# Edge-weight staging and wait granularity in the gather, scale and segment-sum pipeline

A Trainium2 kernel in raw Bass, reviewed for correctness before it was run.

## The reference

~~~python
import numpy as np
import jax
import jax.numpy as jnp
def _softmax(x, axis=-1):
    return jax.nn.softmax(x, axis=axis)
def _gelu(x):
    return jax.nn.gelu(x, approximate=True)
def _silu(x):
    return jax.nn.silu(x)
def _sigmoid(x):
    return jax.nn.sigmoid(x)
def _layernorm(x, axis=-1, eps=1e-05):
    m = jnp.mean(x, axis=axis, keepdims=True)
    v = jnp.var(x, axis=axis, keepdims=True)
    return (x - m) / jnp.sqrt(v + eps)
def _scatter_add(tgt, idx, src, axis=0):
    return tgt.at[idx].add(src)
def _segment_sum(src, seg, n):
    return jax.ops.segment_sum(src, seg, n)
kernel_name = 'mk_gnn_resnorm_d1_gnn_r8_74b01e'
def setup_inputs(seed: int=0):
    np.random.seed(seed)
    _w = jnp.asarray
    def _rec_inputs():
        import jax
        import jax.numpy as jnp
        _gk = jax.random.key(seed)
        x = -8.776e-05 + 1 * jax.random.normal(jax.random.fold_in(_gk, 1), (6250, 256), jnp.float32)
        src = jax.random.randint(jax.random.fold_in(_gk, 2), (100000,), 0, 6250, jnp.int32)
        dst = jax.random.randint(jax.random.fold_in(_gk, 3), (100000,), 0, 6250, jnp.int32)
        _o = jnp.argsort(dst, stable=True)
        src = src[_o]
        dst = dst[_o]
        edge_type_16 = jax.random.randint(jax.random.fold_in(_gk, 12), (100000,), 0, 16, jnp.int32)
        edge_weight1 = jax.random.uniform(jax.random.fold_in(_gk, 13), (100000, 1), jnp.float32, 0.0, 0.999998)
        return (x, src, dst, edge_type_16, edge_weight1)
    x, src, dst, edge_type_16, edge_weight1 = _rec_inputs()
    def _L0_gnn_setup():
        import jax, jax.numpy as jnp
        import numpy as np
        N_NODES = 2500
        N_EDGES = 40000
        NUM_RELS = 16
        IN_FEAT = 256
        OUT_FEAT = 256
        key = jax.random.key(seed)
        k_h, k_w, k_n, k_s, k_d, k_r = jax.random.split(key, 6)
        h = jax.random.normal(k_h, (N_NODES, IN_FEAT), dtype=jnp.float32)
        weight = jax.random.normal(k_w, (NUM_RELS, IN_FEAT, OUT_FEAT), dtype=jnp.float32)
        norm = jax.random.uniform(k_n, (N_EDGES, 1), dtype=jnp.float32)
        src = jax.random.randint(k_s, (N_EDGES,), 0, N_NODES, dtype=jnp.int32)
        dst = jax.random.randint(k_d, (N_EDGES,), 0, N_NODES, dtype=jnp.int32)
        rel_type = jax.random.randint(k_r, (N_EDGES,), 0, NUM_RELS, dtype=jnp.int32)
        return {'h': h, 'weight': weight, 'norm': norm, 'src': src, 'dst': dst, 'rel_type': rel_type}
    _L0_gnn_all = _L0_gnn_setup()
    _L0_gnn_in = {k: v for k, v in _L0_gnn_all.items() if k in ('weight',)}
    del _L0_gnn_all
    return {'x': x, 'src': src, 'dst': dst, 'edge_type_16': edge_type_16, 'edge_weight1': edge_weight1, 'L0_gnn_weight': _L0_gnn_in['weight']}
def reference(x, src, dst, edge_type_16, edge_weight1, L0_gnn_weight):
    import jax
    import jax.numpy as jnp
    def _L0_gnn_ref(h, weight, norm, src, dst, rel_type):
        import jax, jax.numpy as jnp
        import numpy as np
        N_NODES = 2500
        N_EDGES = 40000
        NUM_RELS = 16
        IN_FEAT = 256
        OUT_FEAT = 256
        transformed = jnp.einsum('ni,rio->rno', h, weight)
        msg = transformed[rel_type, src] * norm
        out = jax.ops.segment_sum(msg, dst, num_segments=h.shape[0])
        return out
    x = _layernorm(x + _L0_gnn_ref(x, L0_gnn_weight, edge_weight1, src, dst, edge_type_16), axis=-1)
    return x
_drawn_inputs = setup_inputs
def setup_inputs(seed=0):
    import zlib
    import numpy as np
    out = dict(_drawn_inputs(seed))
    spreads = {}
    factors = {}
    for name, (base, spread) in spreads.items():
        noise = np.random.default_rng([zlib.crc32(name.encode()), seed]).standard_normal(out[name].shape)
        drawn = base * np.exp(spread * noise) if base else spread * noise
        out[name] = jnp.asarray(drawn.astype(out[name].dtype))
    for name, factor in factors.items():
        out[name] = (out[name] * factor).astype(out[name].dtype)
    return out
~~~

## The kernel before

This version passed the check below.

~~~python
import concourse.bass as bass
from concourse import mybir
from contextlib import ExitStack
P = 128
EPS = 1e-5
def resnorm_gnn(nc, x_cols, weight, src_lanes, rel_lanes, dst_lanes, norm_lanes,
                dst_groups, out):
    f32, f32r, i32 = mybir.dt.float32, mybir.dt.float32r, mybir.dt.int32
    ALU, ACT, AX = mybir.AluOpType, mybir.ActivationFunctionType, mybir.AxisListType
    NODES, F = out.shape
    RELS = 2 * weight.shape[0]
    TILES = x_cols.shape[1] // P
    HALVES = F // P
    PAIRS = RELS // 2
    CHUNKS = src_lanes.shape[1]
    GROUP = 8
    HALF_GROUP = GROUP // 2
    GROUPS = CHUNKS // GROUP
    SLOTS = 2 * GROUP
    BATCH = 4
    BATCHES = TILES // BATCH
    ROW = RELS * F
    LAST = NODES - (TILES - 1) * P
    assert TILES % (2 * BATCH) == 1 and GROUPS % 2 == 0
    table = nc.dram_tensor("table", [TILES * P * RELS, F], f32).ap()
    first_dram = nc.dram_tensor("first_dram", [GROUPS, 1], i32).ap()
    further_dram = nc.dram_tensor("further_dram", [GROUPS, 1], i32).ap()
    table_tiles = table.rearrange("(t p r) f -> t p (r f)", p=P, r=RELS)
    xc = x_cols.rearrange("(h p) n -> p h n", p=P)
    ctx = ExitStack()
    with ctx:
        def sb(name, shape, dt):
            return ctx.enter_context(nc.sbuf_tensor(name, shape, dt))
        def sem(name):
            return ctx.enter_context(nc.semaphore(name))
        stage = sb("stage", [P, 2, ROW], f32)
        w_raw = stage[:, :, :].rearrange("p a (k h n) -> p (a k) h n", h=HALVES, n=2 * F)
        rows = stage[:, :, :].rearrange("p a (s f) -> p (a s) f", f=F)
        w_split = sb("w_split", [P, 2, PAIRS, HALVES, 2 * F], f32r)
        msg = w_split[:, :, :, :, :].rearrange("p a k h (two f) -> p a (k h two) f", two=2)
        onehot = sb("onehot", [P, GROUP, P], f32r)
        x_raw = sb("x_raw", [P, 2, HALVES, P], f32)
        x_split = sb("x_split", [P, 2, 2, HALVES, P], f32r)
        acc = sb("acc", [P, HALVES, (TILES + 1) * P], f32)
        src_sb = sb("src_sb", [P, CHUNKS], i32)
        rel_sb = sb("rel_sb", [P, CHUNKS], i32)
        row_sb = sb("row_sb", [P, CHUNKS], i32)
        dst_sb = sb("dst_sb", [P, CHUNKS], i32)
        dst_off = sb("dst_off", [P, CHUNKS], f32)
        norm_sb = sb("norm_sb", [P, CHUNKS], f32)
        dst_rel = sb("dst_rel", [P, GROUP], f32)
        row_now = sb("row_now", [P, SLOTS], i32)
        lane = sb("lane", [P, P], f32)
        window_base = sb("window_base", [P, TILES], f32)
        ident = sb("ident", [P, P], f32)
        first_all = sb("first_all", [P, GROUPS], i32)
        dst_g = sb("dst_g", [GROUPS, GROUP * P], i32)
        span = sb("span", [GROUPS, 3], i32)
        further_col = sb("further_col", [GROUPS, 1], i32)
        further = sb("further", [1, GROUPS], i32)
        stats = sb("stats", [P, 2, BATCH, 6], f32)
        mean_var = sb("mean_var", [P, 2, BATCH, 2], f32)
        std = sb("std", [P, 2, BATCH], f32)
        rstd = sb("rstd", [P, 2, BATCH], f32)
        shift = sb("shift", [P, 2, BATCH], f32)
        out_sb = rows[:, 0:2 * BATCH, :]
        eps = sb("eps", [P, 1], f32)
        psum = ctx.enter_context(nc.psum_tensor("psum", [P, PAIRS, 2 * F], f32))
        bank = [psum[:, k, :] for k in range(PAIRS)]
        w_in = [sem(f"w_in{k}") for k in range(PAIRS)]
        x_in = [sem("x_in0"), sem("x_in1")]
        w_hi_done, w_lo_done = sem("w_hi_done"), sem("w_lo_done")
        x_hi_done, x_lo_done = sem("x_hi_done"), sem("x_lo_done")
        bank_done = sem("bank_done")
        evac_act, evac_dve = sem("evac_act"), sem("evac_dve")
        stored = [sem("stored0"), sem("stored1")]
        edges_in, acc_in = sem("edges_in"), sem("acc_in")
        consts, span_done, span_out, ranges_in = sem("consts"), sem("span_done"), sem("span_out"), sem("ranges_in")
        ident_zero, acc_tail, dst_off_done = sem("ident_zero"), sem("acc_tail"), sem("dst_off_done")
        rows_named, row_now_done = sem("rows_named"), sem("row_now_done")
        gathered = [sem(f"gathered{s}") for s in range(SLOTS)]
        pool_passed = sem("pool_passed")
        hi_done, lo_done = sem("hi_done"), sem("lo_done")
        dst_rel_done = sem("dst_rel_done")
        onehot_first, onehot_more = sem("onehot_first"), sem("onehot_more")
        sum_first, sum_more = sem("sum_first"), sem("sum_more")
        all_added = sem("all_added")
        acc_done, turned = sem("acc_done"), sem("turned")
        stats_done, aggr_done, std_done, rstd_done = sem("stats_done"), sem("aggr_done"), sem("std_done"), sem("rstd_done")
        shift_done, stats_seen = sem("shift_done"), sem("stats_seen")
        norm_dve, norm_act = sem("norm_dve"), sem("norm_act")
        out_done = [sem("out_done0"), sem("out_done1")]
        block = ctx.enter_context(nc.Block())
        def col(t, i, n=1):
            return t[:, bass.ds(i, n)]
        @block.sync
        def _(sp):
            def load_x(n, b):
                sp.dma_start(x_raw[:, b], xc[:, :, bass.ds(n * P, P)]).then_inc(x_in[b], 16)
            def store(n, b):
                sp.wait_ge(evac_act, (PAIRS // 2) * (n + 1))
                sp.wait_ge(evac_dve, (PAIRS // 2) * (n + 1))
                sp.dma_start(table_tiles[bass.ds(n, 1)].rearrange("a p n -> (a p) n"),
                             stage[:, b]).then_inc(stored[b], 16)
            load_x(0, 0)
            for k in range(PAIRS):
                sp.dma_start(w_raw[:, k].rearrange("p h n -> p (h n)"), weight[k]).then_inc(w_in[k], 16)
                if k == 0:
                    load_x(1, 1)
            sp.dma_start(acc[:, :, 0:TILES * P], xc).then_inc(acc_in, 16)
            sp.wait_ge(x_lo_done, 1)
            load_x(2, 0)
            store(0, 0)
            with sp.Fori(0, TILES // 2 - 1) as i:
                for b in (1, 0):
                    n = 2 * i + 2 - b
                    sp.wait_ge(x_lo_done, n + 1)
                    load_x(n + 2, b)
                    store(n, b)
            for n, b in ((TILES - 2, 1), (TILES - 1, 0)):
                store(n, b)
            sp.wait_ge(span_done, 4)
            sp.dma_start(first_dram[:, :], span[:, 0:1]).then_inc(span_out, 16)
            sp.dma_start(further_dram[:, :], further_col[:, :]).then_inc(span_out, 16)
            sp.wait_ge(span_out, 32)
            sp.dma_start(first_all[:, :], first_dram.rearrange("g a -> a g").to_broadcast([P, GROUPS])).then_inc(ranges_in, 16)
            sp.dma_start(further[:, :], further_dram.rearrange("g a -> a g")).then_inc(ranges_in, 16)
            def store_out(q, b):
                sp.wait_ge(norm_dve, (BATCH // 2) * (q + 1))
                sp.wait_ge(norm_act, (BATCH // 2) * (q + 1))
                sp.dma_start(out[bass.ds(q * BATCH * P, BATCH * P), :].rearrange("(t p) f -> p t f", p=P),
                             out_sb[:, b * BATCH:(b + 1) * BATCH, :]).then_inc(out_done[b], 16)
            with sp.Fori(0, BATCHES // 2) as i:
                store_out(2 * i, 0)
                store_out(2 * i + 1, 1)
            sp.wait_ge(norm_dve, (BATCH // 2) * BATCHES + 1)
            sp.dma_start(out[(TILES - 1) * P:NODES, :], out_sb[0:LAST, 0, :]).then_inc(out_done[0], 16)
            sp.wait_ge(out_done[0], 16 * (BATCHES // 2 + 1))
            sp.wait_ge(out_done[1], 16 * (BATCHES // 2))
        @block.gpsimd
        def _(pool):
            pool.iota(lane[:, :], pattern=[[1, P]], base=0, channel_multiplier=0,
                      allow_small_or_imprecise_dtypes=True).then_inc(consts, 1)
            pool.iota(window_base[:, :], pattern=[[P, TILES]], base=0, channel_multiplier=0,
                      allow_small_or_imprecise_dtypes=True).then_inc(consts, 1)
            pool.memset(eps[:, :], EPS).then_inc(consts, 1)
            pool.memset(acc[:, :, TILES * P:], 0.0).then_inc(acc_tail, 1)
            pool.memset(ident[:, :], 0.0).then_inc(ident_zero, 1)
            pool.wait_ge(ident_zero, 1)
            pool.affine_select(out=ident[:, :], in_=ident[:, :], compare_op=ALU.not_equal, fill=1.0, base=0,
                               pattern=[[-1, P]], channel_multiplier=1).then_inc(consts, 1)
            def gather(g, b):
                pool.wait_ge(row_now_done, g + 1)
                pool.sem_inc(pool_passed, 1)
                for j in range(GROUP):
                    s = b * GROUP + j
                    pool.indirect_dma_start(
                        out=rows[:, s, :], out_offset=None, in_=table[:, :],
                        in_offset=bass.IndirectOffsetOnAxis(ap=row_now[:, s:s + 1], axis=0),
                    ).then_inc(gathered[s], 16)
            pool.wait_ge(stored[0], 16 * (TILES // 2 + 1))
            pool.wait_ge(stored[1], 16 * (TILES // 2))
            gather(0, 0)
            gather(1, 1)
            with nc.Fori(0, (GROUPS - 2) // 4, engines=[pool.engine], hint_back_edge=True) as i:
                for u in range(4):
                    gather(4 * i + 2 + u, u % 2)
        @block.scalar
        def _(act):
            for dst_t, src_t in ((src_sb, src_lanes), (rel_sb, rel_lanes), (dst_sb, dst_lanes), (norm_sb, norm_lanes)):
                act.dma_start(dst_t[:, :], src_t[:, :]).then_inc(edges_in, 16)
            act.dma_start(dst_g[:, :], dst_groups[:, :]).then_inc(edges_in, 16)
            for k in range(PAIRS):
                act.wait_ge(w_in[k], 16)
                nc.scalar.activation(w_split[:, 0, k], w_raw[:, k], ACT.Copy).then_inc(w_hi_done, 1)
            def evacuate(n, b, uses):
                if uses is not None:
                    act.wait_ge(stored[b], 16 * uses)
                for k in range(0, PAIRS, 2):
                    act.wait_ge(bank_done, PAIRS * n + k + 1)
                    nc.scalar.activation(stage[:, b, k * 2 * F:(k + 1) * 2 * F], bank[k],
                                         ACT.Copy).then_inc(evac_act, 1)
            act.wait_ge(w_lo_done, PAIRS)
            evacuate(0, 0, None)
            evacuate(1, 1, None)
            evacuate(2, 0, 1)
            with act.Fori(1, TILES // 2) as i:
                evacuate(2 * i + 1, 1, i)
                evacuate(2 * i + 2, 0, i + 1)
            def name_rows(g, b):
                act.copy(row_now[:, b * GROUP:(b + 1) * GROUP], col(row_sb, g * GROUP, GROUP)).then_inc(row_now_done, 1)
            act.wait_ge(rows_named, 1)
            name_rows(0, 0)
            def scale(g, b, uses, more, first=False):
                if not first:
                    act.wait_ge(onehot_first, g)
                for j in range(GROUP):
                    s = b * GROUP + j
                    if more and j == HALF_GROUP:
                        if not first:
                            act.wait_ge(lo_done, GROUP * g)
                        name_rows(g + 1, 1 - b)
                    act.wait_ge(gathered[s], 16 * (uses + 1))
                    nc.scalar.activation(msg[:, 0, s, :], rows[:, s, :], ACT.Copy,
                                         scale=col(norm_sb, g * GROUP + j)).then_inc(hi_done, 1)
            scale(0, 0, 0, True, first=True)
            scale(1, 1, 0, True)
            with act.Fori(1, GROUPS // 2 - 1) as i:
                scale(2 * i, 0, i, True)
                scale(2 * i + 1, 1, i, True)
            scale(GROUPS - 2, 0, GROUPS // 2 - 1, True)
            scale(GROUPS - 1, 1, GROUPS // 2 - 1, False)
            def normalise(q, b, uses, tiles):
                act.wait_ge(aggr_done, q * BATCH + tiles)
                nc.scalar.activation(std[:, b, 0:tiles], mean_var[:, b, 0:tiles, 1], ACT.Sqrt,
                                     bias=eps[:, 0:1]).then_inc(std_done, 1)
                if tiles == 1:
                    return
                if uses is not None:
                    act.wait_ge(out_done[b], 16 * uses)
                act.wait_ge(shift_done, q + 1)
                for t in range(1, BATCH, 2):
                    nc.scalar.activation(out_sb[:, b * BATCH + t, :], bank[b * BATCH + t][:, 0:F], ACT.Identity,
                                         bias=shift[:, b, t:t + 1], scale=rstd[:, b, t:t + 1]).then_inc(norm_act, 1)
            normalise(0, 0, None, BATCH)
            normalise(1, 1, None, BATCH)
            with act.Fori(1, BATCHES // 2) as i:
                normalise(2 * i, 0, i, BATCH)
                normalise(2 * i + 1, 1, i, BATCH)
            normalise(BATCHES, 0, BATCHES // 2, 1)
        @block.vector
        def _(dve):
            def split_x(n, b, uses):
                dve.wait_ge(x_in[b], 16 * (uses + 1))
                nc.vector.tensor_copy(x_split[:, b, 0], x_raw[:, b]).then_inc(x_hi_done, 1)
                dve.wait_ge(x_hi_done, n + 1)
                nc.vector.tensor_tensor(x_split[:, b, 1], x_raw[:, b], x_split[:, b, 0].bitcast(f32),
                                        ALU.subtract).then_inc(x_lo_done, 1)
            def evacuate(n, b, uses):
                if uses is not None:
                    dve.wait_ge(stored[b], 16 * uses)
                for k in range(1, PAIRS, 2):
                    dve.wait_ge(bank_done, PAIRS * n + k + 1)
                    nc.vector.tensor_copy(stage[:, b, k * 2 * F:(k + 1) * 2 * F],
                                          bank[k]).then_inc(evac_dve, 1)
            split_x(0, 0, 0)
            for k in range(PAIRS):
                dve.wait_ge(w_hi_done, k + 1)
                nc.vector.tensor_tensor(w_split[:, 1, k], w_raw[:, k], w_split[:, 0, k].bitcast(f32),
                                        ALU.subtract).then_inc(w_lo_done, 1)
            split_x(1, 1, 0)
            dve.wait_ge(w_lo_done, PAIRS)
            evacuate(0, 0, None)
            dve.wait_ge(edges_in, 16 * 5)
            nc.vector.scalar_tensor_tensor(out=row_sb[:, :], in0=src_sb[:, :], scalar=float(RELS),
                                           in1=rel_sb[:, :], op0=ALU.mult, op1=ALU.add).then_inc(rows_named, 1)
            nc.vector.tensor_reduce(span[:, 0:1], dst_g[:, :], AX.X, ALU.min).then_inc(span_done, 1)
            nc.vector.tensor_reduce(span[:, 1:2], dst_g[:, :], AX.X, ALU.max).then_inc(span_done, 1)
            dve.wait_ge(span_done, 2)
            nc.vector.tensor_tensor(span[:, 2:3], span[:, 1:2], span[:, 0:1], ALU.subtract).then_inc(span_done, 1)
            dve.wait_ge(span_done, 3)
            nc.vector.tensor_single_scalar(further_col[:, :], span[:, 2:3], P.bit_length() - 1,
                                           ALU.arith_shift_right).then_inc(span_done, 1)
            def tile_step(n, b, i, uses):
                dve.wait_ge(bank_done, PAIRS * n)
                split_x(n + 1, 1 - b, i + 1)
                evacuate(n, b, uses)
            tile_step(1, 1, 0, None)
            tile_step(2, 0, 0, 1)
            with dve.Fori(1, TILES // 2 - 1) as i:
                tile_step(2 * i + 1, 1, i, i)
                tile_step(2 * i + 2, 0, i, i + 1)
            n = TILES - 2
            dve.wait_ge(bank_done, PAIRS * n)
            split_x(n + 1, 0, TILES // 2)
            evacuate(n, 1, TILES // 2 - 1)
            evacuate(n + 1, 0, TILES // 2)
            more = dve.alloc_register("dve_more")
            dve.reg_mov(more, 0)
            def lane_is(offsets, opened):
                nc.vector.tensor_tensor(onehot[:, :, :],
                                        lane[:, :].rearrange("p (a n) -> p a n", a=1).to_broadcast([P, GROUP, P]),
                                        offsets.rearrange("p (g a) -> p g a", a=1).to_broadcast([P, GROUP, P]),
                                        ALU.is_equal).then_inc(opened, 1)
            def add_window(node, b):
                place = acc[:, :, bass.ds(node, P)]
                nc.vector.tensor_tensor(place, place, psum[:, HALVES * b:HALVES * (b + 1), 0:P],
                                        ALU.add).then_inc(acc_done, 1)
            def group(g, b):
                lane_is(col(dst_off, g * GROUP, GROUP), onehot_first)
                for j in range(GROUP):
                    s = b * GROUP + j
                    dve.wait_ge(hi_done, GROUP * g + j + 1)
                    nc.vector.scalar_tensor_tensor(out=msg[:, 1, s, :], in0=rows[:, s, :],
                                                   scalar=col(norm_sb, g * GROUP + j),
                                                   in1=msg[:, 0, s, :].bitcast(f32),
                                                   op0=ALU.mult, op1=ALU.subtract).then_inc(lo_done, 1)
                node = dve.value_load(first_all[0:1, bass.ds(g, 1)], min_val=0, max_val=NODES - 1)
                windows = dve.value_load(further[0:1, bass.ds(g, 1)], min_val=0, max_val=TILES - 1)
                dve.wait_ge(sum_first, g + 1)
                add_window(node, b)
                with dve.If(windows > 0):
                    with dve.Fori(1, windows + 1) as w:
                        nc.vector.tensor_scalar(dst_rel[:, :], col(dst_off, g * GROUP, GROUP), col(window_base, w),
                                                None, ALU.subtract).then_inc(dst_rel_done, 1)
                        dve.reg_add(more, more, 1)
                        dve.wait_ge(dst_rel_done, dve.snap(more))
                        lane_is(dst_rel[:, :], onehot_more)
                        dve.wait_ge(sum_more, dve.snap(more))
                        add_window(nc.s_assert_within(node + w * P, 0, NODES - 1), b)
            dve.wait_ge(consts, 4)
            dve.wait_ge(acc_in, 16)
            dve.wait_ge(acc_tail, 1)
            dve.wait_ge(ranges_in, 32)
            nc.vector.tensor_tensor(dst_off[:, :].rearrange("p (g c) -> p g c", c=GROUP),
                                    dst_sb[:, :].rearrange("p (g c) -> p g c", c=GROUP),
                                    first_all[:, :].rearrange("p (g a) -> p g a", a=1).to_broadcast([P, GROUPS, GROUP]),
                                    ALU.subtract).then_inc(dst_off_done, 1)
            dve.wait_ge(dst_off_done, 1)
            with dve.Fori(0, GROUPS // 2) as i:
                group(2 * i, 0)
                group(2 * i + 1, 1)
            dve.wait_ge(acc_done, dve.snap(more) + GROUPS)
            dve.sem_inc(all_added, 1)
            def normalise(q, b, uses, tiles):
                for t in range(tiles):
                    dve.wait_ge(turned, q * BATCH + t + 1)
                    nc.vector.bn_stats(stats[:, b, t, :], bank[b * BATCH + t][:, 0:F]).then_inc(stats_done, 1)
                dve.wait_ge(stats_done, q * BATCH + tiles)
                dve.sem_inc(stats_seen, 1)
                for t in range(tiles):
                    nc.vector.bn_aggr(mean_var[:, b, t, :], stats[:, b, t, :]).then_inc(aggr_done, 1)
                dve.wait_ge(std_done, q + 1)
                nc.vector.reciprocal(rstd[:, b, 0:tiles], std[:, b, 0:tiles]).then_inc(rstd_done, 1)
                dve.wait_ge(rstd_done, q + 1)
                nc.vector.scalar_tensor_tensor(out=shift[:, b, 0:tiles], in0=mean_var[:, b, 0:tiles, 0], scalar=-1.0,
                                               in1=rstd[:, b, 0:tiles], op0=ALU.mult, op1=ALU.mult).then_inc(shift_done, 1)
                if uses is not None:
                    dve.wait_ge(out_done[b], 16 * uses)
                for t in range(0, tiles, 2):
                    nc.vector.tensor_scalar(out_sb[:, b * BATCH + t, :], bank[b * BATCH + t][:, 0:F],
                                            mean_var[:, b, t, 0:1], rstd[:, b, t:t + 1],
                                            ALU.subtract, ALU.mult).then_inc(norm_dve, 1)
            normalise(0, 0, None, BATCH)
            normalise(1, 1, None, BATCH)
            with dve.Fori(1, BATCHES // 2) as i:
                normalise(2 * i, 0, i, BATCH)
                normalise(2 * i + 1, 1, i, BATCH)
            normalise(BATCHES, 0, BATCHES // 2, 1)
        @block.tensor
        def _(pe):
            PARTS = ((0, 0), (0, 1), (1, 0))
            def transform(n, b, first):
                pe.wait_ge(x_lo_done, n + 1)
                for k in range(PAIRS):
                    if first:
                        pe.wait_ge(w_lo_done, k + 1)
                    else:
                        evac = evac_dve if k % 2 else evac_act
                        pe.wait_ge(evac, (PAIRS // 2) * (n - 1) + k // 2 + 1)
                    steps = [(a, c, h) for a, c in PARTS for h in range(HALVES)]
                    for m, (a, c, h) in enumerate(steps):
                        last = nc.tensor.matmul(bank[k], x_split[:, b, a, h], w_split[:, c, k, h],
                                                start=m == 0, stop=m == len(steps) - 1)
                    last.then_inc(bank_done, 1)
            transform(0, 0, True)
            with pe.Fori(0, TILES // 2) as i:
                transform(2 * i + 1, 1, False)
                transform(2 * i + 2, 0, False)
            more = pe.alloc_register("pe_more")
            pe.reg_mov(more, 0)
            def sum_chunk(b, j, done):
                s = b * GROUP + j
                for h in range(HALVES):
                    for a in range(2):
                        last = nc.tensor.matmul(psum[:, HALVES * b + h, 0:P], msg[:, a, s, h * P:(h + 1) * P],
                                                onehot[:, j, :], start=j == 0 and a == 0,
                                                stop=j == GROUP - 1 and a == 1)
                if j == GROUP - 1:
                    last.then_inc(done, 1)
            def group(g, b):
                windows = pe.value_load(further[0:1, bass.ds(g, 1)], min_val=0, max_val=TILES - 1)
                pe.wait_ge(onehot_first, g + 1)
                for j in range(GROUP):
                    pe.wait_ge(lo_done, GROUP * g + j + 1)
                    sum_chunk(b, j, sum_first)
                with pe.If(windows > 0):
                    with pe.Fori(1, windows + 1):
                        pe.reg_add(more, more, 1)
                        pe.wait_ge(onehot_more, pe.snap(more))
                        for j in range(GROUP):
                            sum_chunk(b, j, sum_more)
            pe.wait_ge(evac_act, (PAIRS // 2) * TILES)
            pe.wait_ge(evac_dve, (PAIRS // 2) * TILES)
            pe.wait_ge(ranges_in, 32)
            with pe.Fori(0, GROUPS // 2) as i:
                group(2 * i, 0)
                group(2 * i + 1, 1)
            def turn(q, b, tiles, first):
                for t in range(tiles):
                    if not first:
                        pe.wait_ge(norm_act if t % 2 else norm_dve, (BATCH // 2) * (q - 2) + t // 2 + 1)
                    for h in range(HALVES):
                        last = nc.tensor.transpose(bank[b * BATCH + t][:, h * P:(h + 1) * P],
                                                   acc[:, h, bass.ds((q * BATCH + t) * P, P)], ident[:, :])
                    last.then_inc(turned, 1)
            pe.wait_ge(consts, 4)
            pe.wait_ge(all_added, 1)
            for q in range(BATCHES):
                turn(q, q % 2, BATCH, q < 2)
            turn(BATCHES, 0, 1, False)
def kernel(x, src, dst, edge_type_16, edge_weight1, L0_gnn_weight):
    import numpy as np
    import concourse.bacc as bacc
    from concourse.bass_utils import run_bass_kernel_spmd
    x, w = np.asarray(x), np.asarray(L0_gnn_weight)
    nodes, feats = x.shape
    rels = w.shape[0]
    edges = np.asarray(src).shape[0]
    tiles = -(-nodes // P)
    group = 8
    chunks = -(-edges // (P * 2 * group)) * 2 * group
    x_rows = np.concatenate([x, np.zeros((tiles * P - nodes, feats), x.dtype)])
    def padded(a, fill):
        a = np.asarray(a).reshape(-1)
        return np.concatenate([a, np.full(chunks * P - edges, fill, a.dtype)])
    def lanes(a):
        return np.ascontiguousarray(a.reshape(chunks, P).T)
    dst_flat = padded(dst, nodes - 1)
    arrays = {
        "x_cols": np.ascontiguousarray(x_rows.T),
        "weight": np.ascontiguousarray(w.reshape(rels // 2, 2, feats // P, P, feats).transpose(0, 3, 2, 1, 4))
                    .reshape(rels // 2, P, -1),
        "src_lanes": lanes(padded(src, 0)),
        "rel_lanes": lanes(padded(edge_type_16, 0)),
        "dst_lanes": lanes(dst_flat),
        "norm_lanes": lanes(padded(edge_weight1, 0)),
        "dst_groups": dst_flat.reshape(chunks // group, group * P),
    }
    nc = bacc.Bacc("TRN2", target_bir_lowering=False, num_devices=1)
    args = [nc.dram_tensor(n, a.shape, mybir.dt.from_np(a.dtype), kind="ExternalInput").ap()
            for n, a in arrays.items()]
    out = nc.dram_tensor("out", (nodes, feats), mybir.dt.float32, kind="ExternalOutput").ap()
    resnorm_gnn(nc, *args, out)
    result = run_bass_kernel_spmd(nc, [arrays], core_ids=[0])
    return result.results[0]["out"]
~~~

## The change

The edge weights of each group of eight chunks are copied into a small two-slot buffer, `norm_now`, beside the row numbers in `row_now`. ScalarE and VectorE then take their per-partition scale from a fixed address instead of a register-computed column of `norm_sb`. VectorE and TensorE also wait once per pair of chunks rather than once per chunk, which halves these per-chunk semaphore waits in the edge loop. The arithmetic is unchanged.

~~~diff
--- before.py
+++ after.py
@@ -49,8 +49,9 @@
         dst_off = sb("dst_off", [P, CHUNKS], f32)
         norm_sb = sb("norm_sb", [P, CHUNKS], f32)
         dst_rel = sb("dst_rel", [P, GROUP], f32)
         row_now = sb("row_now", [P, SLOTS], i32)
+        norm_now = sb("norm_now", [P, SLOTS], f32)
         lane = sb("lane", [P, P], f32)
         window_base = sb("window_base", [P, TILES], f32)
         ident = sb("ident", [P, P], f32)
         first_all = sb("first_all", [P, GROUPS], i32)
@@ -76,9 +77,9 @@
         stored = [sem("stored0"), sem("stored1")]
         edges_in, acc_in = sem("edges_in"), sem("acc_in")
         consts, span_done, span_out, ranges_in = sem("consts"), sem("span_done"), sem("span_out"), sem("ranges_in")
         ident_zero, acc_tail, dst_off_done = sem("ident_zero"), sem("acc_tail"), sem("dst_off_done")
-        rows_named, row_now_done = sem("rows_named"), sem("row_now_done")
+        rows_named, row_now_done, norm_now_done = sem("rows_named"), sem("row_now_done"), sem("norm_now_done")
         gathered = [sem(f"gathered{s}") for s in range(SLOTS)]
         pool_passed = sem("pool_passed")
         hi_done, lo_done = sem("hi_done"), sem("lo_done")
         dst_rel_done = sem("dst_rel_done")
@@ -187,12 +188,14 @@
             with act.Fori(1, TILES // 2) as i:
                 evacuate(2 * i + 1, 1, i)
                 evacuate(2 * i + 2, 0, i + 1)
             def name_rows(g, b):
+                act.copy(norm_now[:, b * GROUP:(b + 1) * GROUP], col(norm_sb, g * GROUP, GROUP)).then_inc(norm_now_done, 1)
                 act.copy(row_now[:, b * GROUP:(b + 1) * GROUP], col(row_sb, g * GROUP, GROUP)).then_inc(row_now_done, 1)
             act.wait_ge(rows_named, 1)
             name_rows(0, 0)
             def scale(g, b, uses, more, first=False):
+                act.wait_ge(norm_now_done, g + 1)
                 if not first:
                     act.wait_ge(onehot_first, g)
                 for j in range(GROUP):
                     s = b * GROUP + j
@@ -201,9 +204,9 @@
                             act.wait_ge(lo_done, GROUP * g)
                         name_rows(g + 1, 1 - b)
                     act.wait_ge(gathered[s], 16 * (uses + 1))
                     nc.scalar.activation(msg[:, 0, s, :], rows[:, s, :], ACT.Copy,
-                                         scale=col(norm_sb, g * GROUP + j)).then_inc(hi_done, 1)
+                                         scale=norm_now[:, s:s + 1]).then_inc(hi_done, 1)
             scale(0, 0, 0, True, first=True)
             scale(1, 1, 0, True)
             with act.Fori(1, GROUPS // 2 - 1) as i:
                 scale(2 * i, 0, i, True)
@@ -289,11 +292,12 @@
             def group(g, b):
                 lane_is(col(dst_off, g * GROUP, GROUP), onehot_first)
                 for j in range(GROUP):
                     s = b * GROUP + j
-                    dve.wait_ge(hi_done, GROUP * g + j + 1)
+                    if j % 2 == 0:
+                        dve.wait_ge(hi_done, GROUP * g + j + 2)
                     nc.vector.scalar_tensor_tensor(out=msg[:, 1, s, :], in0=rows[:, s, :],
-                                                   scalar=col(norm_sb, g * GROUP + j),
+                                                   scalar=norm_now[:, s:s + 1],
                                                    in1=msg[:, 0, s, :].bitcast(f32),
                                                    op0=ALU.mult, op1=ALU.subtract).then_inc(lo_done, 1)
                 node = dve.value_load(first_all[0:1, bass.ds(g, 1)], min_val=0, max_val=NODES - 1)
                 windows = dve.value_load(further[0:1, bass.ds(g, 1)], min_val=0, max_val=TILES - 1)
@@ -381,9 +385,10 @@
             def group(g, b):
                 windows = pe.value_load(further[0:1, bass.ds(g, 1)], min_val=0, max_val=TILES - 1)
                 pe.wait_ge(onehot_first, g + 1)
                 for j in range(GROUP):
-                    pe.wait_ge(lo_done, GROUP * g + j + 1)
+                    if j % 2 == 0:
+                        pe.wait_ge(lo_done, GROUP * g + j + 2)
                     sum_chunk(b, j, sum_first)
                 with pe.If(windows > 0):
                     with pe.Fori(1, windows + 1):
                         pe.reg_add(more, more, 1)
~~~

## The check

The check is the build for the chip, then a run in the instruction-level simulator with its race detector on. The run must end, and the outputs must be finite and agree with the reference within bounds. The ways it can end:

A. it passes
B. a data race: two accesses to the same memory (SBUF, PSUM or DRAM) that nothing orders, a PSUM bank conflict among them
C. a semaphore race: a wait that different increments can meet, or an increment or clear that is not ordered with a wait and can change what the wait sees
D. deadlock or hang: instructions wait on each other for ever, whether the build finds the cycle, the simulator stops, or the run times out
E. NaN or inf turns up in an output or on the way
F. wrong values: finite, but they differ from the reference by more than the check allows
G. a read of memory that was never written or still holds another tile's data, or an access out of bounds
H. the build refuses the kernel: no space, an operand or instruction that the hardware rules do not allow, or a check of the builder such as low-precision accumulation
I. the chip stops the program with an error

## The review, before the run

Sizes: 100000 edges give CHUNKS = 784 and GROUPS = 98; TILES = 49. Group g uses half b = g % 2 of the sixteen slots.

**norm_now, write before read.** ScalarE writes it in `name_rows` and reads it as `scale=norm_now[:, s:s + 1]`. This is a read-after-write on one engine, so program order alone is not trusted. `act.wait_ge(norm_now_done, g + 1)` stands before the chunk loop. `name_rows(0, 0)` precedes `scale(0)`, and `name_rows(g + 1, 1 - b)` sits in `scale(g)`. Exactly g+1 increments have therefore been issued when `scale(g)` waits. The last is `scale(97)`, which waits for 98 with 98 issued. VectorE reads the buffer only after `hi_done`, and each counted activation follows that wait, so its read is ordered too.

**norm_now, reuse.** This is the place that deserves the least trust. `name_rows(g+1, 1-b)` overwrites the half that group g-1 used. Before it comes `act.wait_ge(lo_done, GROUP * g)`, so all eight VectorE instructions of group g-1 have finished reading. The last pair of that group waited for `hi_done` at 8(g-1)+8 = 8g, so ScalarE's own reads are finished as well. With g = 1, `lo_done >= 8` precedes overwriting half 0 with group 2. The unguarded `name_rows(1, 1)` in `scale(0)` writes a half never used before.

**norm_sb source.** ScalarE reads it after `rows_named`. VectorE increments that only after `edges_in >= 80`, which covers all five loads.

**row_now.** Its copy now follows the norm copy, but both follow the same `lo_done` wait on one in-order engine. Gathers of group g-1 have landed by then, because `hi_done` of that group required `gathered`.

**VectorE waits.** At j = 0, 2, 4, 6 the wait is for 8g+2, 8g+4, 8g+6, 8g+8. Each covers both j and j+1, so no odd chunk reads `msg[:, 0, s]` or `rows[:, s]` early. The two instructions of a pair write different `msg[:, 1, s]` slots and do not depend on each other. Their SBUF inputs all start at partition 0, so the quadrant hang in the Trainium skill's VectorE page does not apply.

**TensorE waits.** The same totals on `lo_done` cover `msg[:, 1, s]` for both chunks. They cover `msg[:, 0, s]` through VectorE's earlier `hi_done` wait. The maximum, 8g+8, equals what VectorE issues before it waits on `sum_first`.

**Deadlock.** ScalarE emits four `hi_done` of group g before it waits on `lo_done >= 8g`. That wait needs only `hi_done = 8g`, which is already emitted. VectorE's first pair needs 8g+2, inside those four; its third needs 8g+6, which follows once group g-1 is finished. `gather(g)` needs `row_now_done >= g+1`, set halfway through `scale(g-1)` after `lo_done >= 8(g-1)`. No cycle closes, and the pair wait never asks beyond the current group.

**Semaphores.** `norm_now_done` and `hi_done` rise only on ScalarE and `lo_done` only on VectorE, each in program order. No wait can be met by a different mix of increments.

**msg, rows, onehot and PSUM reuse.** `act.wait_ge(onehot_first, g)` still follows the `add_window` calls of group g-2, so TensorE has finished with that `msg` half. `rows` is refilled only after `lo_done` of group g-2. The next `lane_is` still follows the `sum_first` and `sum_more` waits. PSUM banks alternate by b as before, and TensorE returns to a pair only after `onehot_first >= g+1`, which follows the earlier `add_window`.

**Space and operands.** `norm_now` adds 64 bytes per partition to about 185 kB, under the roughly 208 KiB usable. It is fp32 in a `[P, 1]` slice, the same form as the old operand. One more semaphore leaves the total below the 256 on the core, of which some are reserved.

**Numerics.** The ScalarE fp32 copy leaves the weight unchanged, and both the high part and the remainder use the same staged value. The split products and accumulation order are unchanged.

Chances: A 93%, B 3%, C 1%, D 1%, E 0%, F 1%, G 0%, H 1%, I 0%.

Forecast: A

## The result

The version passed the check.

## Which parts matter

Each of these was run through the same check:

- the change without its part at lines 205 to 205 (from `scale=col(norm_sb, g * GROUP + j)).then_inc(hi_done, 1)`) of the kernel before: passed the check
- the change without its part at lines 293 to 385 (from `dve.wait_ge(hi_done, GROUP * g + j + 1)`) of the kernel before: passed the check

## Why

The change passed, and so did both versions with one of its parts left out. The full pass shows that the check found no fault. Which line carries each ordering is read from the code.

**Writing `norm_now` before reading it.** ScalarE both writes the slots and uses them as a per-partition scale. `act.wait_ge(norm_now_done, g + 1)` stands before the chunk loop of `scale(g)`. By then `name_rows` has been called for groups 0 to g, which is g+1 increments; the last case is 98 against 98. VectorE reads the same slots only after `dve.wait_ge(hi_done, GROUP * g + j + 2)`. The activations that raise `hi_done` follow ScalarE's wait, so VectorE is ordered through them.

**Writing it again.** `name_rows(g + 1, 1 - b)` reuses the half of group g-1. It stands after `act.wait_ge(lo_done, GROUP * g)`, so all eight VectorE instructions of group g-1 have finished. The last of them required `hi_done` to reach 8g, so ScalarE's reads of that half have finished as well. For `scale(1)` the wait is for 8, and the half of group 0 then takes group 2. Placing the norm copy ahead of this wait could have put new weights under a VectorE read still to come (not run).

**The paired waits.** At j = 0, 2, 4 and 6 the values are 8g+2, 8g+4, 8g+6 and 8g+8, so each wait covers chunks j and j+1. GROUP is 8, so no pair crosses into the next group.

Two small slips show why the offset matters; neither was run.
- Keeping `+ 1` at even j would let an odd chunk read `msg[:, 0, s]` early on VectorE, or `msg[:, 1, s]` early on TensorE.
- Pairing on odd j with `+ 2` would ask for 8g+9 at j = 7. In group 0 TensorE would wait for `lo_done` at 9 before the last chunk's matmuls, which raise `sum_first`. VectorE issues eight increments and then stands at `dve.wait_ge(sum_first, g + 1)`, ahead of its ninth. Each would wait for the other.

**No cycle between ScalarE and VectorE.** ScalarE emits four `hi_done` of group g before `act.wait_ge(lo_done, GROUP * g)`. That wait needs only group g-1, whose eight `hi_done` were emitted earlier.

**Numerics.** VectorE computes `rows * weight - hi`, so the sum of both parts follows the weight VectorE reads, up to the rounding of the remainder. In the full change that weight is `norm_now`. Without the part at line 205, ScalarE scales by `norm_sb` while VectorE still reads `norm_now`, and the check passed. Without the part at lines 293 to 385, ScalarE scales by `norm_now` while VectorE reads `norm_sb` and the old per-chunk waits return; that passed too. The two sources therefore agree well enough to be mixed. The full run and the first variant are the stronger evidence that `norm_now` holds the right weights, because the second would partly correct a wrong high part.

**Not settled.** No run removed `norm_now_done`, moved the copy, or lowered a wait below what its reads need (the variant without lines 293 to 385 only brought back the old per-chunk waits), so whether each guard is necessary is not shown. No timing was shown, so nothing says whether fewer waits or the fixed address make the kernel faster.

## On a chip

The Trainium skill's VectorE page reports that on trn2 a same-engine `[P, 1]` scale operand can be read stale when no semaphore stands between writer and reader; the code has that wait on `norm_now_done`, but no chip run is shown. Whether the change saves time on a chip rests on nothing shown.

## The review in hindsight

The forecast of a pass was right. The deciding step was the reuse of the two-slot buffer: "Before it comes `act.wait_ge(lo_done, GROUP * g)`, so all eight VectorE instructions of group g-1 have finished reading", together with the observation that the same count implies ScalarE's own reads are over. The second deciding step was working out the pair waits as 8g+2 to 8g+8 and noting that the maximum equals what VectorE issues before it waits on `sum_first`. That closed both the early read of an odd chunk and a TensorE wait that can never be met.

The numerics paragraph said that both parts use the same staged value. That is true. Both mixed versions passed, so the two parts may also read the weight from different buffers; no run gave those buffers different values. No real flaw was found in the review's ordering argument.

## What to carry to other kernels

When a value moves from a whole-kernel table into a small rotating buffer, list every engine that reads the slot and find the wait before the overwrite that covers the last of them. When waits are merged, the merged value must cover the last item of the batch and stay within what the producer issues before it waits for something that the consumer does only behind the merged wait. Check for a semaphore between a writer and a reader of a `[P, 1]` scale operand even on the same engine: the Trainium skill's VectorE page measured stale reads when the very next instruction used such an operand without one.
